# A change to a kernel

A Trainium2 kernel in raw Bass. Each change is traced through the code before it is run; then its result is given, and at the end why.

## The inputs

The reference program's inputs, by name, type and shape:

~~~text
x: float32 [8, 256, 256]
ctx_768: float32 [8, 256, 192]
g_xattn: float32 [2]
g_ffn: float32 [2]
L0_xattn_q_w: float32 [256, 256]
L0_xattn_q_b: float32 [256]
L0_xattn_kv_w: float32 [192, 512]
L0_xattn_kv_b: float32 [512]
L0_xattn_proj_w: float32 [256, 256]
L0_xattn_proj_b: float32 [256]
L0_ffn_gate_w: float32 [8, 256]
L0_ffn_correction_bias: float32 [8]
L0_ffn_Wg: float32 [8, 256, 128]
L0_ffn_Wu: float32 [8, 256, 128]
L0_ffn_Wd: float32 [8, 128, 256]
L0_ffn_Wg_s: float32 [256, 128]
L0_ffn_Wu_s: float32 [256, 128]
L0_ffn_Wd_s: float32 [128, 256]
L1_xattn_Wq: float32 [256, 256]
L1_xattn_bq: float32 [256]
L1_xattn_Wk: float32 [192, 256]
L1_xattn_bk: float32 [256]
L1_xattn_Wv: float32 [192, 256]
L1_xattn_bv: float32 [256]
L1_xattn_Wo: float32 [256, 256]
L1_xattn_bo: float32 [256]
L1_ffn_Wr: float32 [256, 8]
L1_ffn_br: float32 [8]
L1_ffn_W1: float32 [8, 256, 1024]
L1_ffn_b1: float32 [8, 1024]
L1_ffn_W2: float32 [8, 1024, 256]
L1_ffn_b2: float32 [8, 256]
~~~

## The kernel

This version passes the check below. Parts that the changes do not touch are left out, as marked.

~~~python
from contextlib import ExitStack
from functools import partial
from math import prod
import concourse.bass as bass
from concourse import mybir
F32 = mybir.dt.float32
F32R = mybir.dt.float32r
I32 = mybir.dt.int32
BF16 = mybir.dt.bfloat16
U32 = mybir.dt.uint32
ALU = mybir.AluOpType
ACT = mybir.ActivationFunctionType
AX = mybir.AxisListType.X
P = 128
LOG_P = 7
NB, S, D = 8, 256, 256
CTX = 192
H, HD = 16, 16
TT = S // P
NT = NB * TT
KC = D // P
E0, I0 = 8, 128
# ... lines 23 to 29 stand in the diff
NEG_INF = -1e9
STACK = 4 * HD
FULL = 96
ROWS = FULL + 2
PE_COLUMN = 0.42
PASSES = 4
PE_STRIP = 32
DVE_NS, DVE_COLUMN = 60, 1.04
ACT_NS, ACT_COLUMN = 50, 0.83
POOL_NS, POOL_COLUMN = 100, 1.3
SP_NS, SP_COLUMN = 60, 0.0
SIGNAL_NS = 150
DMA_START, DMA_END, DMA_BYTE = 1400, 900, 1 / 360
def columns(fn):
    return max((prod(v.shape[1:]) for v in (*fn.args, *fn.keywords.values()) if isinstance(v, bass.AP)), default=0)
class Queue:
# ... lines 46 to 48 left out
        self.eng, self.sem, self.ops, self.count, self.seen = eng, sem, [], 0, {}
        self.fixed, self.per_column, self.now = fixed, per_column, 0.0
    def wait(self, *marks):
        for mark in marks:
            if mark is None:
                continue
            sem, value = mark
            if self.seen.get(sem.name, 0) < value:
                self.seen[sem.name] = value
                self.ops.append(partial(self.eng.wait_ge, sem, value))
                self.now = max(self.now, when([mark]))
    def put(self, fn):
        self.ops.append(fn)
        self.now += self.cost(fn)
    def cost(self, fn):
        return self.fixed + self.per_column * columns(fn)
    def mark(self, fn):
        self.count += 1
        self.ops.append(lambda: fn().then_inc(self.sem, 1))
        self.now += self.cost(fn)
        self.due[self.sem.name, self.count] = self.now + SIGNAL_NS
        return (self.sem, self.count)
    def load(self, sem, fn):
        sem.total += 16
        self.ops.append(lambda: fn().then_inc(sem.sem, 16))
        self.now += self.fixed
        start = max(self.now + DMA_START, Queue.dma_free)
        ap = fn.args[0] if isinstance(fn, partial) else None
        Queue.dma_free = start + DMA_BYTE * (4 * prod(ap.shape) if ap is not None and isinstance(ap, bass.AP) else 0)
        self.due[sem.sem.name, sem.total] = Queue.dma_free + DMA_END
        return (sem.sem, sem.total)
# ... lines 80 to 82 left out
class TensorQueue(Queue):
    def cost(self, fn):
        out, weights = fn.args[0:2]
        n = prod(out.shape[1:]) * (PASSES if weights.dtype == F32 else 1)
        return self.fixed + self.per_column * n * (out.shape[0] / P if out.shape[0] == PE_STRIP else 1)
def when(marks):
    return max((Queue.due.get((m[0].name, m[1]), 0.0) for m in marks if m), default=0.0)
class DmaSem:
    def __init__(self, sem):
        self.sem, self.total = sem, 0
class Slot:
    def __init__(self, t):
        self.t, self.free, self.held, self.ready = t, [], False, None
    def release(self, *marks):
        self.free, self.held = list(marks), False
BUSY = "busy"
class Ring:
    def __init__(self, *tensors):
        self.slots = [Slot(t) for t in tensors]
    def take(self):
        while all(s.held for s in self.slots):
            yield BUSY
        slot = min((s for s in self.slots if not s.held), key=lambda s: when(s.free))
        slot.held = True
        return slot
    def grab(self):
        slot = min((s for s in self.slots if not s.held), key=lambda s: when(s.free))
        slot.held = True
        return slot
def weave(stages, clock):
    turn = {n: 0.0 for n in range(len(stages))}
    busy = set()
    while turn:
        n = min((n for n in turn if n not in busy), key=lambda n: max(turn[n], clock.now))
        marks = next(stages[n], None)
        if marks == BUSY:
            busy.add(n)
            continue
        if marks is None:
            del turn[n]
        else:
            turn[n] = when(marks)
        busy.clear()
def build(nc, a, out):
    es = ExitStack()
    tens = ExitStack()
    def sem(name):
        return es.enter_context(nc.semaphore(name))
    def sb(name, shape, dt=F32, scope=None):
        return (scope or es).enter_context(nc.sbuf_tensor(name, shape, dt))
    def dma_sem(name):
        return DmaSem(sem(name))
    PE = TensorQueue(nc.tensor, sem("pe_done"), 0, PE_COLUMN)
    DV = Queue(nc.vector, sem("dve_done"), DVE_NS, DVE_COLUMN)
    AC = Queue(nc.scalar, sem("act_done"), ACT_NS, ACT_COLUMN)
    PO = Queue(nc.gpsimd, sem("pool_done"), POOL_NS, POOL_COLUMN)
    SP = Queue(nc.sync, sem("sp_done"), SP_NS, SP_COLUMN)
# ... lines 140 to 145 left out
    xn1_dram = nc.dram_tensor("rows1", (NB * S + P, D + E1), F32).ap()
    banks = [es.enter_context(nc.psum_tensor(f"bank{i}", [P, 512], F32)) for i in range(8)]
    value_banks = Ring(banks[0])
    work_banks = Ring(*banks[1:8])
    x = sb("x", [P, NT, D])
    ident = sb("ident", [P, P])
    ones = sb("ones", [P, P])
    tg = sb("tg", [P, 4])
    zero_row = sb("zero_row", [P, D + E1])
    g_raw = sb("g_raw", [P, 4])
    norm_small = Ring(*[(sb(f"stats{i}", [P, TT, 6]), sb(f"moments{i}", [P, TT, 2]), sb(f"rstd{i}", [P, 4, TT]))
                        for i in range(3)])
    minus_half = sb("minus_half", [P, TT])
    before = sb("before", [P, 8, 8])
    after = sb("after", [P, 8, 8])
    keep_row = sb("keep_row", [P, 1], I32)
    mask = sb("mask", [P, NT, E1], BF16)
# ... lines 163 to 171 stand in the diff
    spare_row = sb("spare_row", [P, 1])
    tile_start = sb("tile_start", [P, TOPK1 * NT])
    row_no = sb("row_no", [P, 1])
    x_ready = [None] * NB
    wait_const = []
    def const(fn):
        PO.wait(*wait_const[-1:])
        m = PO.mark(fn)
        wait_const.append(m)
        return m
    const(partial(nc.gpsimd.memset, ident[:, :], 0.0))
    ident_ready = const(partial(nc.gpsimd.affine_select, out=ident[:, :], in_=ident[:, :], compare_op=ALU.not_equal,
                                                  fill=1.0, base=0, pattern=[[-1, P]], channel_multiplier=1))
# ... lines 185 to 187 left out
    SP.load(gates_in, partial(nc.sync.dma_start, g_raw[:, 0:2], a["g_xattn"].partition_broadcast(P)))
    m = SP.load(gates_in, partial(nc.sync.dma_start, g_raw[:, 2:4], a["g_ffn"].partition_broadcast(P)))
# ... lines 190 to 192 left out
    def sba(name, shape, dt=F32):
        return sb(name, shape, dt, A)
    x_in = [dma_sem(f"x_in{b}") for b in range(NB)]
    def load_x(b):
        m = SP.load(x_in[b], partial(nc.sync.dma_start,
# ... lines 198 to 200 left out
    for i, slot in enumerate(ctx_tok.slots):
        slot.sem = dma_sem(f"ctx_in{i}")
# ... lines 203 to 210 left out
    def load_attention_weights(l):
# ... lines 212 to 230 left out
        ):
            columns = src is q_col or src is k_col
            m = SP.load(attn_w_in[l], partial(nc.sync.dma_start,
                dst, src, allow_slow_non_contiguous=columns))
        attn_w_loaded[l] = m
    def scale_queries(l):
        DV.wait(attn_w_loaded[l])
        DV.mark(partial(nc.vector.tensor_scalar, qkb[l][:, 0, :], qkb[l][:, 0, :], QSCALE, None, ALU.mult))
        attn_w_ready[l] = DV.mark(partial(nc.vector.tensor_scalar, wq[l][:, :, :], wq[l][:, :, :], QSCALE, None, ALU.mult))
    def load_ctx(b):
        slot = yield from ctx_tok.take()
        SP.wait(*slot.free)
        slot.ready = SP.load(slot.sem, partial(nc.sync.dma_start,
            slot.t[:, :, :], a["ctx_768"][b].rearrange("(t p) d -> p t d", p=P)))
        return slot
# ... lines 246 to 257 left out
    for k in range(KC):
        rows = slice(k * P, k * P + P)
        for t, w, shared in ((w_gate0, a["L0_ffn_Wg"], a["L0_ffn_Wg_s"]), (w_up0, a["L0_ffn_Wu"], a["L0_ffn_Wu_s"])):
            loads0.append((t[:, k, 0:E0, :], w[:, rows, :].rearrange("e p i -> p e i")))
            loads0.append((t[:, k, E0, :], shared[rows, :]))
    loads0.append((w_down0[:, 0:E0, :], a["L0_ffn_Wd"].rearrange("e i d -> i e d")))
    loads0.append((w_down0[:, E0, :], a["L0_ffn_Wd_s"]))
    def load_experts0():
        nonlocal ffn0_w
        for dst, src in loads0:
            ffn0_w = SP.load(ffn0_in, partial(nc.sync.dma_start, dst, src))
# ... lines 269 to 274 left out
    for i, slot in enumerate(ctxT.slots):
        slot.sem = dma_sem(f"ctxT_in{i}")
    split = Ring(*[(sba(f"hi{i}", [P, KC, S], F32R), sba(f"lo{i}", [P, KC, S], F32R)) for i in range(2)])
# ... lines 278 to 283 left out
    for i, slot in enumerate(lower.slots):
        slot.sem = dma_sem(f"lower_in{i}")
# ... lines 286 to 310 left out
    for half in range(2):
        m = const(partial(nc.gpsimd.affine_select, out=cw_sel_f[:, :], in_=cw_sel_f[:, :], compare_op=ALU.not_equal,
                          fill=1.0, base=-half * E0, pattern=[[-1, E0]], channel_multiplier=1))
    DV.wait(m)
    cw_sel_ready = DV.mark(partial(nc.vector.tensor_copy, cw_sel[:, :], cw_sel_f[:, :]))
    const(partial(nc.gpsimd.memset, before[:, :, :], 1.0))
    const(partial(nc.gpsimd.affine_select, out=before[:, :, :], in_=before[:, :, :], compare_op=ALU.is_gt, fill=0.0,
                                    base=0, pattern=[[1, 8], [-1, 8]], channel_multiplier=0))
    const(partial(nc.gpsimd.memset, after[:, :, :], 1.0))
    order_ready = const(partial(nc.gpsimd.affine_select, out=after[:, :, :], in_=after[:, :, :], compare_op=ALU.is_gt,
                                                  fill=0.0, base=0, pattern=[[-1, 8], [1, 8]],
                                                  channel_multiplier=0))
    const(partial(nc.gpsimd.memset, tri[:, :], 1.0))
    const(partial(nc.gpsimd.affine_select, out=tri[:, :], in_=tri[:, :], compare_op=ALU.is_gt, fill=0.0,
# ... lines 325 to 333 stand in the diff
        (spare_row[:, :], [[0, 1]], NB * S + 1, 1),
        (tile_start[:, :], [[0, TOPK1], [P, NT]], 0, 0),
        (row_no[:, :], [[0, 1]], 1, 1),
    ):
        no_ready = const(partial(nc.gpsimd.iota, t, pattern, base=base, channel_multiplier=by_partition,
                                 allow_small_or_imprecise_dtypes=True))
    def dv(fn, *waits):
        DV.wait(*waits)
        return DV.mark(fn)
    finished = set()
    def until(*names):
        while not finished.issuperset(names):
            yield BUSY
    def layer_norm(b, slot_n, slot_t):
# ... lines 348 to 356 left out
        PO.wait(m_mom, half_ready)
        m = PO.mark(partial(nc.gpsimd.tensor_scalar, r[:, 0, :], moments[:, :, 1], EPS, None, ALU.add))
        for fn in (
            partial(nc.gpsimd.tensor_tensor, r[:, 1, :], r[:, 0, :], minus_half[:, :], ALU.pow),
            partial(nc.gpsimd.tensor_tensor, r[:, 2, :], r[:, 1, :], r[:, 1, :], ALU.mult),
            partial(nc.gpsimd.tensor_tensor, r[:, 2, :], r[:, 2, :], r[:, 0, :], ALU.mult),
            partial(nc.gpsimd.tensor_scalar, r[:, 2, :], r[:, 2, :], -0.5, 1.5, ALU.mult, ALU.add),
            partial(nc.gpsimd.tensor_tensor, r[:, 3, :], r[:, 1, :], r[:, 2, :], ALU.mult),
        ):
            PO.wait(m)
            m = PO.mark(fn)
        yield [m, *slot_n.free]
        DV.wait(m, *slot_n.free)
        for t in range(TT):
            m_n = DV.mark(partial(nc.vector.tensor_scalar,
                slot_n.t[:, t, :], x[:, TT * b + t, :], moments[:, t, 0:1], r[:, 3, t:t + 1],
                ALU.subtract, ALU.mult))
        s.release(m_n)
        slot_n.ready = m_n
        yield [m_n]
        bank = yield from work_banks.take()
        PE.wait(m_n, ident_ready, *bank.free)
        for k in range(KC):
            for t in range(TT):
                o = k * S + t * P
                tr = partial(nc.tensor.transpose,
                    bank.t[:, o:o + P], slot_n.t[:, t, k * P:k * P + P], ident[:, :])
                m = PE.mark(tr) if (k, t) == (KC - 1, TT - 1) else PE.put(tr)
# ... lines 385 to 387 left out
        slot_t.ready = AC.mark(partial(nc.scalar.activation,
            slot_t.t[:, :, :].rearrange("p k s -> p (k s)"), bank.t[:, :], ACT.Copy))
# ... lines 390 to 403 left out
    def context(b, l):
        cT = yield from ctxT.take()
        if l == 0:
            slot = yield from load_ctx(b)
            yield [slot.ready]
            bank = yield from work_banks.take()
            PE.wait(slot.ready, ident_ready, *bank.free)
            for t in range(TT):
                PE.put(partial(nc.tensor.transpose, bank.t[:, t * P:t * P + P], slot.t[:, t, 0:P], ident[:, :]))
            for t in range(TT):
                tr = partial(nc.tensor.transpose, bank.t[0:CTX - P, S + t * P:S + t * P + P],
                                                slot.t[:, t, P:CTX], ident[:, :])
                m = PE.mark(tr) if t == TT - 1 else PE.put(tr)
            slot.release(m)
# ... lines 418 to 427 left out
        else:
            yield [ctxT_stored[b], *cT.free]
            SP.wait(ctxT_stored[b], *cT.free)
            SP.load(cT.sem, partial(nc.sync.dma_start, cT.t[:, 0, :], ctxT_dram[b, 0]))
            cT.ready = SP.load(cT.sem, partial(nc.sync.dma_start,
# ... lines 433 to 435 left out
    def hi_lo(b, l, which, source, weights, rows):
        yield [source.ready, attn_w_ready[l]]
        bank = yield from work_banks.take()
        PE.wait(source.ready, attn_w_ready[l], *bank.free)
        for mt in range(KC):
            for n, (k, r) in enumerate(rows):
                mm = partial(nc.tensor.matmul,
# ... lines 443 to 453 left out
        for mt in range(KC):
            m_h = AC.mark(partial(nc.scalar.activation, hs[:, mt, :], bank.t[:, mt * S:mt * S + S], ACT.Identity,
                                  bias=qkb[l][:, which, mt:mt + 1]))
        yield [m_h]
        DV.wait(m_h, *s.free)
        for mt in range(KC):
            m_l = DV.mark(partial(nc.vector.scalar_tensor_tensor, ls[:, mt, :], bank.t[:, mt * S:mt * S + S],
# ... lines 461 to 464 left out
        SP.wait(m_h, m_l)
        for part, t in enumerate((hs, ls)):
# ... lines 467 to 469 left out
        if l == 1:
            scratch = yield from clipped.take()
            lo_flat = ls[:, :, :].bitcast(F32).rearrange("p k s -> p (k s)")
            AC.wait(m_l, *scratch.free)
# ... lines 474 to 483 left out
        for blk in range(STACK // HD):
            part = (blk // 2) if which == 0 else (blk % 2)
# ... lines 486 to 496 left out
    def queries(b, l):
# ... lines 498 to 501 left out
        xT = yield from xnT.take()
# ... lines 503 to 505 left out
    def value_rows(b, l):
        yield from until(("k product", b, l), *([("value rows", b - 1, l)] if b else []))
        cT = contexts[b, l]
        bank = yield from work_banks.take()
        PE.wait(cT.ready, attn_w_ready[l], *bank.free)
        for kt in range(2):
            for k, r in CTX_CHUNKS:
                mm = partial(nc.tensor.matmul,
# ... lines 514 to 522 left out
        v.ready = DV.mark(partial(nc.vector.tensor_tensor,
            v.t[:, :, :, 0:HD], bank.t[:, :].rearrange("p (k h d) -> p k h d", k=2, d=HD),
            vb[l][:, :].rearrange("p (h d) -> p h d", d=HD).unsqueeze(1).broadcast_to([P, 2, H, HD]), ALU.add))
        bank.release(v.ready)
        finished.add(("value rows", b, l))
        if l == 1:
# ... lines 529 to 531 left out
            for kt in range(2):
                mm = partial(nc.tensor.matmul, bank.t[0:32, 0:D].rearrange("p (h d) -> p h d", d=HD),
# ... lines 534 to 544 left out
    def maxima(b, l):
# ... lines 546 to 549 left out
        for h in range(H + 1):
            yield [sq.ready, sk.ready]
            if h < H:
                bank = yield from work_banks.take()
                PE.wait(sq.ready, sk.ready, *bank.free)
                for t in range(TT):
                    mm = partial(nc.tensor.matmul, bank.t[:, t * S:t * S + S], sq.t[0:FULL, h, t * P:t * P + P],
# ... lines 557 to 570 left out
        m_h = DV.mark(partial(nc.vector.tensor_scalar, sh.t[:, 0, :].bitcast(F32R), flat, -1.0, None, ALU.mult))
        m_b = DV.mark(partial(nc.vector.tensor_scalar, sh.t[:, 2, :], flat, -1.0, -CLAMP, ALU.mult, ALU.add))
        m_l = dv(partial(nc.vector.scalar_tensor_tensor, sh.t[:, 1, :].bitcast(F32R), flat, -1.0, sh.t[:, 0, :],
# ... lines 574 to 576 left out
        bank = yield from work_banks.take()
        PE.wait(m_l, m_b, *bank.free)
# ... lines 579 to 598 left out
    def attend(b, l):
# ... lines 600 to 604 left out
        def load_lower(h):
# ... lines 606 to 608 left out
            low.ready = SP.load(low.sem, partial(nc.sync.dma_start,
# ... lines 610 to 616 left out
        for h in range(H + 2):
            if h < H:
# ... lines 619 to 625 left out
                for kt in range(2):
                    mm = partial(nc.tensor.matmul,
# ... lines 628 to 651 left out
            if len(exps) > 1 or h >= H and exps:
# ... lines 653 to 657 left out
                c, half = hv % 4, (hv // 4) % 2
                PE.wait(p.ready, v.ready)
                for kt in range(2):
                    mm = partial(nc.tensor.matmul, vbank.t[32 * c:32 * c + 32, half * S:half * S + S],
# ... lines 662 to 668 left out
        sq.free = sk.free = v.free = [m]
# ... lines 670 to 672 left out
    def value_out(b, l, pair):
# ... lines 674 to 681 left out
        bank = yield from work_banks.take()
        PE.wait(m, *bank.free)
        for t in range(TT):
            for g in range(2):
                o = (t * 2 + g) * P
                tr = partial(nc.tensor.transpose, bank.t[:, o:o + P], w.t[:, g, t * P:t * P + P], ident[:, :])
# ... lines 688 to 699 left out
        o.ready = m
        finished.add(("normal", b, l, pair))
    def output(b, l):
# ... lines 703 to 705 left out
        bank = yield from work_banks.take()
        PE.wait(o.ready, *bank.free)
        for k in range(KC):
            for t in range(TT):
                c = k * S + t * P
                tr = partial(nc.tensor.transpose, bank.t[:, c:c + P], o.t[:, t, k * P:k * P + P], ident[:, :])
# ... lines 712 to 719 left out
        bank = yield from work_banks.take()
        PE.wait(m, *bank.free)
        for t in range(TT):
            for k in range(KC):
                mm = partial(nc.tensor.matmul,
# ... lines 725 to 755 left out
    def rank_of(values_ap, ranks, n, m):
# ... lines 757 to 762 left out
        m1 = DV.mark(partial(nc.vector.tensor_tensor, pa, j, i, ALU.is_ge))
        m2 = DV.mark(partial(nc.vector.tensor_tensor, pb, j, i, ALU.is_gt))
        m1 = dv(partial(nc.vector.tensor_tensor, pa, pa, bef, ALU.mult), m1)
        m2 = dv(partial(nc.vector.tensor_tensor, pb, pb, aft, ALU.mult), m2)
        m1 = dv(partial(nc.vector.tensor_tensor, pa, pa, pb, ALU.add), m1, m2)
        m = dv(partial(nc.vector.tensor_reduce, ranks, pa, AX, ALU.add), m1)
        pairs.free = [m]
        return m
    gate_wT_ready = []
    def transpose_gate():
        yield [ffn0_w]
        bank = yield from work_banks.take()
        PE.wait(ffn0_w, ident_ready, *bank.free)
        for k in range(KC):
            tr = partial(nc.tensor.transpose, bank.t[:, k * E0:k * E0 + E0], gate_rows[:, k * P:k * P + P],
# ... lines 778 to 785 left out
    def experts0(b):
        yield from until(("output", b, 0), *([("routed0", b - 1)] if b else []))
        slot_n = yield from xn.take()
        xT = yield from xnT.take()
# ... lines 790 to 794 left out
        bank = yield from work_banks.take()
        PE.wait(xT.ready, *gate_wT_ready, *bank.free)
        for t in range(TT):
            for k in range(KC):
                mm = partial(nc.tensor.matmul,
# ... lines 800 to 831 left out
        hl = yield from cw_hl.take()
# ... lines 833 to 837 left out
        bank = yield from work_banks.take()
        PE.wait(m, *bank.free)
        for t in range(TT):
            tr = partial(nc.tensor.transpose, bank.t[0:2 * E0, t * P:t * P + P], hl.t[:, t, :], ident[:, :])
# ... lines 842 to 846 left out
        cw.ready = AC.mark(partial(nc.scalar.activation, cw.t[:, :], bank.t[0:2 * E0, 0:S], ACT.Copy))
# ... lines 848 to 851 left out
        order = [E0] + list(range(E0))
        hiddens = []
        for n in range(E0 + 2):
            if n <= E0:
# ... lines 856 to 858 left out
                for half, w in enumerate((w_gate0, w_up0)):
                    for k in range(KC):
                        mm = partial(nc.tensor.matmul,
# ... lines 862 to 868 left out
            if hiddens:
# ... lines 870 to 872 left out
                for t in range(TT):
                    mm = partial(nc.tensor.matmul,
# ... lines 875 to 917 left out
    def guard():
# ... lines 919 to 923 left out
        bank = yield from work_banks.take()
# ... lines 925 to 937 left out
        bank = yield from work_banks.take()
        PE.wait(m, *bank.free)
        for k in range(KC):
            tr = partial(nc.tensor.transpose, bank.t[:, k * NB:k * NB + NB], vm[:, k * P:k * P + P],
# ... lines 942 to 949 left out
        bank = yield from work_banks.take()
        PE.wait(m, *bank.free)
        for k in range(KC):
            mm = partial(nc.tensor.matmul, bank.t[0:NB, 0:D], vmT[:, k, :], wo[1][:, k, :], start=k == 0, stop=k == 1)
# ... lines 954 to 962 left out
        for slot in (*xn1.slots, *z_in.slots, *alt_row.slots):
            slot.free = [experts0_done[-1]]
        finished.add("guard")
    WIDE = D + E1
# ... lines 967 to 974 left out
    for i, slot in enumerate(z_in.slots):
        slot.sem = dma_sem(f"z_in{i}")
# ... lines 977 to 996 left out
    def finish(b):
# ... lines 998 to 1001 left out
        SP.load(z.sem, partial(nc.sync.dma_start, z.t[:, :, :], z_dram[b].rearrange("(t p) d -> p t d", p=P)))
        m = SP.load(z.sem, partial(nc.sync.dma_start, alt.t, zalt_dram[b].partition_broadcast(P)))
# ... lines 1004 to 1019 left out
        n.free = wide_rows.free
        xT = yield from xnT.take()
        yield from layer_norm(b, n, xT)
        yield [xT.ready]
        bank = yield from work_banks.take()
        PE.wait(xT.ready, router_w, *bank.free)
        for t in range(TT):
            for k in range(KC):
                mm = partial(nc.tensor.matmul,
                    bank.t[:, t * E1:t * E1 + E1], xT.t[:, k, t * P:t * P + P], wr[:, k, :],
                    start=k == 0, stop=k == KC - 1)
                m = PE.mark(mm) if (t, k) == (TT - 1, KC - 1) else PE.put(mm)
        xT.release(m)
        rt = yield from route1.take()
        row = lambda i: rt.t[:, i, :, :]
        wide = lambda ap: ap.broadcast_to([P, TT, E1])
        yield [m, *rt.free]
        lg = row(0)
        m = dv(partial(nc.vector.tensor_tensor,
            lg, bank.t[:, 0:TT * E1].rearrange("p (t e) -> p t e", t=TT),
            br[:, :].unsqueeze(1).broadcast_to([P, TT, E1]), ALU.add), m, router_w, *rt.free)
# ... lines 1041 to 1044 left out
        m_mask = dv(partial(nc.vector.tensor_scalar, mask[:, tiles, :], row(1), TOPK1 - 0.5, None, ALU.is_lt), m_rank)
        DV.wait(m_rank)
        for r in range(TOPK1):
            m_pick = DV.mark(partial(nc.vector.tensor_scalar, picks[:, r, tiles, :], row(1), float(r), None, ALU.is_equal))
        m_max = dv(partial(nc.vector.tensor_reduce, row(7)[:, :, 0], lg, AX, ALU.max))
        m = dv(partial(nc.vector.tensor_tensor, row(2), lg, mask[:, tiles, :], ALU.mult), m_mask)
        m1 = dv(partial(nc.vector.tensor_scalar, row(3), mask[:, tiles, :], -NEG_INF, NEG_INF, ALU.mult, ALU.add), m_mask)
        m = dv(partial(nc.vector.tensor_tensor, row(2), row(2), row(3), ALU.add), m, m1)
        m = dv(partial(nc.vector.tensor_tensor, row(2), row(2), wide(row(7)[:, :, 0:1]), ALU.subtract), m, m_max)
# ... lines 1054 to 1056 left out
        if b == 0:
            prefix["bank"] = yield from work_banks.take()
            PE.wait(*prefix["bank"].free)
        else:
            yield from until(("counted", b - 1))
        counts = prefix["bank"]
        PE.wait(m_mask, tri_ready)
        for t in range(TT * b, TT * b + TT):
            PE.put(partial(nc.tensor.matmul, counts.t[:, t * E1:t * E1 + E1], tri[:, :], mask[:, t, :],
                           start=t == 0, stop=False, skip_group_check=True))
            later = NT - 1 - t
            if later:
                PE.put(partial(nc.tensor.matmul,
                    counts.t[:, (t + 1) * E1:NT * E1].rearrange("p (t e) -> p t e", e=E1), ones_bf[:, :],
                    mask[:, t:t + 1, :].broadcast_to([P, later, E1]), start=False, stop=False, skip_group_check=True))
            counts.ready = PE.mark(partial(nc.tensor.matmul, counts.t[:, NT * E1:NT * E1 + E1], ones_bf[:, :],
                                           mask[:, t, :], start=False, stop=t == NT - 1, skip_group_check=True))
        finished.add(("counted", b))
        yield [m]
        m = dv(partial(nc.vector.tensor_reduce, row(7)[:, :, 1], row(3), AX, ALU.add), m)
        m = dv(partial(nc.vector.reciprocal, row(7)[:, :, 2], row(7)[:, :, 1]), m)
        m = dv(partial(nc.vector.tensor_scalar, row(7)[:, :, 3], row(7)[:, :, 2], tg[:, 3:4], None, ALU.mult), m)
        m = dv(partial(nc.vector.tensor_tensor, row(4), row(3), wide(row(7)[:, :, 3:4]), ALU.mult), m)
        m = dv(partial(nc.vector.tensor_tensor, wide_rows.t[:, :, D:WIDE], row(4), mask[:, tiles, :], ALU.mult), m)
# ... lines 1081 to 1084 left out
        rows_written.append(SP.load(xn1_out[b], partial(nc.sync.dma_start,
            xn1_dram[b * S:b * S + S, :].rearrange("(t p) d -> p t d", p=P), wide_rows.t[:, :, :])))
        wide_rows.release(rows_written[-1], *n.free)
    def later_loads():
        yield from until(("stacking", 0, 0, 0))
        load_experts0()
        yield from until(("maxima", 0, 0))
# ... lines 1092 to 1094 left out
        finished.add("weights 1")
        yield from until(("experts0", 0))
        load_router()
    stages = [later_loads()]
    for b in range(NB):
        for l in range(2):
            stages += [output(b, l), value_out(b, l, 1), value_out(b, l, 0), attend(b, l), maxima(b, l),
                       queries(b, l), keys(b, l), value_rows(b, l)]
    stages += [experts0(b) for b in range(NB)]
    stages += [guard()] + [finish(b) for b in range(NB)]
    weave(stages, PE)
    m_counts = prefix["bank"].ready
    counts_bank = prefix["bank"]
    tail = [(q.sem, q.count) for q in (PE, DV, AC, PO)] + rows_written
    tens.close()
    for q in (PE, DV, AC, PO, SP):
        q.wait(*tail)
    b1 = sb("b1", [E1, H1])
    b2 = sb("b2", [E1, D])
# ... lines 1114 to 1144 stand in the diff
    counts_bank.release(m)
    m = dv(partial(nc.vector.tensor_tensor, slots_pick[:, :, :, :], picks[:, :, :, :],
                   slots_all[:, :, :].unsqueeze(1).broadcast_to([P, TOPK1, NT, E1]), ALU.mult), m)
    m = dv(partial(nc.vector.tensor_reduce, slot_f[:, :], slots_pick[:, :, :, :].rearrange("p r t e -> p (r t) e"),
                   AX, ALU.add), m)
# ... lines 1150 to 1167 stand in the diff
    m = dv(partial(nc.vector.tensor_tensor, ended[:, :, :], block_no[:, :, :],
                                     c(3).unsqueeze(1).broadcast_to([P, BLOCKS, E1]), ALU.is_ge), m_end, no_ready)
    m = dv(partial(nc.vector.tensor_reduce, block_e[:, :], ended[:, :, :], AX, ALU.add), m)
    m_be = dv(partial(nc.vector.tensor_scalar, block_e[:, :], block_e[:, :], E1 - 1.0, None, ALU.min), m)
    block_ready = dv(partial(nc.vector.tensor_copy, block_i[:, :], block_e[:, :]), m_be)
    onehot = sb("onehot", [P, BLOCKS, E1])
    onehotT = sb("onehotT", [P, BLOCKS])
    b1_all = sb("b1_all", [P, JH, BLOCKS])
    onehotT_ready = dv(partial(nc.vector.tensor_scalar, onehotT[:, :], block_e[:, :], part_no[:, 0:1], None,
                                                 ALU.is_equal), m_be, no_ready)
    onehot_ready = dv(partial(nc.vector.tensor_tensor, onehot[:, :, :],
        expert_row[:, :].unsqueeze(1).broadcast_to([P, BLOCKS, E1]),
        block_e[:, :].unsqueeze(2).broadcast_to([P, BLOCKS, E1]), ALU.is_equal), m_be, no_ready)
    b1_bank = work_banks.grab()
    PE.wait(biases, onehotT_ready, *b1_bank.free)
    for j in range(JH):
        mm = partial(nc.tensor.matmul, b1_bank.t[:, j * BLOCKS:j * BLOCKS + BLOCKS], b1[:, j * P:j * P + P],
                     onehotT[0:E1, :], start=True, stop=True)
        m_b1 = PE.mark(mm) if j == JH - 1 else PE.put(mm)
    AC.wait(m_b1)
    b1_ready = AC.mark(partial(nc.scalar.activation, b1_all[:, :, :].rearrange("p j b -> p (j b)"),
# ... lines 1189 to 1343 stand in the diff
        SP.play()
    @block.tensor
    def _(_engine):
        PE.play()
    @block.vector
    def _(_engine):
        DV.play()
    @block.scalar
    def _(_engine):
        AC.play()
    @block.gpsimd
    def _(_engine):
        PO.play()
    es.close()
def kernel(**inputs):
# ... lines 1359 to 1363 left out
    for name, value in inputs.items():
        v = np.ascontiguousarray(value)
        arrays[f"in_{name}"] = v
        aps[name] = nc.dram_tensor(f"in_{name}", v.shape, mybir.dt.from_np(v.dtype), kind="ExternalInput").ap()
    out = nc.dram_tensor("out_x", (NB * S + P, D), F32, kind="ExternalOutput").ap()
# ... lines 1369 to 1371 left out
~~~

## The check

Each version is built for the chip and then run in the instruction-level simulator with its race detector on. The run must end, and the outputs must be finite and agree with the reference within bounds. A version can fail by a data race, a semaphore race, a deadlock, NaN or inf, wrong values, a read of memory that it has not written, or a refusal by the build. The simulator fills memory that was never written with NaN and refuses most reads of bytes that still belong to an earlier tile.

## Change 1, to the kernel above

~~~diff
--- before.py
+++ after.py
@@ -23,7 +23,10 @@
 NG, TKG, TOPK0 = 4, 2, 4
 E1, H1, TOPK1 = 8, 1024, 2
 JH = H1 // P
-BLOCKS = NB * S * TOPK1 // P + E1 - 1
+SLOTS = 256
+BT = SLOTS // P
+BLOCKS = NB * S * TOPK1 // SLOTS + E1 - 1
+COLS = BLOCKS * BT
 CLAMP = 10000.0
 EPS = 1e-5
 QSCALE = HD ** -0.5
@@ -163,9 +166,9 @@
     picks = sb("picks", [P, TOPK1, NT, E1])
     tri = sb("tri", [P, P], BF16)
     ones_bf = sb("ones_bf", [P, P], BF16)
-    steps = sb("steps", [P, E1, NB * S // P])
+    steps = sb("steps", [P, E1, NB * S // SLOTS])
     block_no = sb("block_no", [P, BLOCKS, E1])
-    block_row = sb("block_row", [P, BLOCKS])
+    column_row = sb("column_row", [P, COLS])
     place_row = sb("place_row", [P, P])
     expert_row = sb("expert_row", [P, E1])
     part_no = sb("part_no", [P, 1])
@@ -325,9 +328,9 @@
                   base=0, pattern=[[1, P]], channel_multiplier=-1))
     tri_ready = const(partial(nc.gpsimd.memset, ones_bf[:, :], 1.0))
     for t, pattern, base, by_partition in (
-        (steps[:, :, :], [[0, E1], [P, NB * S // P]], 0, 0),
+        (steps[:, :, :], [[0, E1], [SLOTS, NB * S // SLOTS]], 0, 0),
         (block_no[:, :, :], [[1, BLOCKS], [0, E1]], 0, 0),
-        (block_row[:, :], [[1, BLOCKS]], 0, 0),
+        (column_row[:, :], [[1, COLS]], 0, 0),
         (place_row[:, :], [[1, P]], 0, 0),
         (expert_row[:, :], [[1, E1]], 0, 0),
         (part_no[:, :], [[0, 1]], 0, 1),
@@ -1114,31 +1117,28 @@
     biases_in = dma_sem("biases_in")
     SP.load(biases_in, partial(nc.sync.dma_start, b1[:, :], a["L1_ffn_b1"]))
     biases = SP.load(biases_in, partial(nc.sync.dma_start, b2[:, :], a["L1_ffn_b2"]))
-    W1S = 3
-    w1 = Ring(*[sb(f"w1_{i}", [P, KC, H1]) for i in range(W1S)])
-    w2 = Ring(*[sb(f"w2_{i}", [P, JH, D]) for i in range(W1S)])
     PICKS = TOPK1 * NT
     cnt = sb("cnt", [P, 6, E1])
     c = lambda i: cnt[:, i, :]
-    over = sb("over", [P, E1, NB * S // P])
+    over = sb("over", [P, E1, NB * S // SLOTS])
     cum = sb("cum", [P, E1, E1])
     m = dv(partial(nc.vector.tensor_copy, c(0), counts_bank.t[:, NT * E1:NT * E1 + E1]), m_counts)
-    m = dv(partial(nc.vector.tensor_tensor, over[:, :, :], c(0).unsqueeze(2).broadcast_to([P, E1, NB * S // P]),
+    m = dv(partial(nc.vector.tensor_tensor, over[:, :, :], c(0).unsqueeze(2).broadcast_to([P, E1, NB * S // SLOTS]),
                    steps[:, :, :], ALU.is_gt), m, no_ready)
     m = dv(partial(nc.vector.tensor_reduce, c(1), over[:, :, :], AX, ALU.add), m)
     m = dv(partial(nc.vector.tensor_tensor, cum[:, :, :], before[:, :, :], c(1).unsqueeze(1).broadcast_to([P, E1, E1]),
                                      ALU.mult), m)
     m = dv(partial(nc.vector.tensor_reduce, c(2), cum[:, :, :], AX, ALU.add), m)
-    m_first = dv(partial(nc.vector.tensor_scalar, c(4), c(2), float(P), None, ALU.mult), m)
+    m_first = dv(partial(nc.vector.tensor_scalar, c(4), c(2), float(SLOTS), None, ALU.mult), m)
     m_end = dv(partial(nc.vector.tensor_tensor, c(3), c(2), c(1), ALU.add), m)
     slots_all = sb("slots_all", [P, NT, E1])
     slots_pick = sb("slots_pick", [P, TOPK1, NT, E1])
     slot_f = sb("slot_f", [P, PICKS])
     slot_i = sb("slot_i", [P, 3, PICKS], I32)
-    place_block = sb("place_block", [P, 2, PICKS])
+    place_tile = sb("place_tile", [P, 2, PICKS])
     at_place = sb("at_place", [P, PICKS, P], BF16)
-    in_block = sb("in_block", [P, PICKS, BLOCKS])
-    in_block_no = sb("in_block_no", [P, PICKS, 2, BLOCKS], BF16)
+    in_tile = sb("in_tile", [P, PICKS, COLS])
+    in_tile_no = sb("in_tile_no", [P, PICKS, 2, COLS], BF16)
     m = dv(partial(nc.vector.tensor_tensor, slots_all[:, :, :],
         counts_bank.t[:, 0:NT * E1].rearrange("p (t e) -> p t e", e=E1),
         c(4).unsqueeze(1).broadcast_to([P, NT, E1]), ALU.add), m_first)
@@ -1150,18 +1150,18 @@
     m = dv(partial(nc.vector.tensor_copy, slot_i[:, 0, :], slot_f[:, :]), m)
     m1 = dv(partial(nc.vector.tensor_scalar, slot_i[:, 1, :], slot_i[:, 0, :], P - 1, None, ALU.bitwise_and), m)
     m2 = dv(partial(nc.vector.tensor_scalar, slot_i[:, 2, :], slot_i[:, 0, :], LOG_P, None, ALU.logical_shift_right), m)
-    m_split = dv(partial(nc.vector.tensor_copy, place_block[:, :, :], slot_i[:, 1:3, :]), m1, m2)
-    m = dv(partial(nc.vector.tensor_tensor, in_block[:, :, :],
-                   place_block[:, 1, :].unsqueeze(2).broadcast_to([P, PICKS, BLOCKS]),
-                   block_row[:, :].unsqueeze(1).broadcast_to([P, PICKS, BLOCKS]), ALU.is_equal), m_split, no_ready)
+    m_split = dv(partial(nc.vector.tensor_copy, place_tile[:, :, :], slot_i[:, 1:3, :]), m1, m2)
+    m = dv(partial(nc.vector.tensor_tensor, in_tile[:, :, :],
+                   place_tile[:, 1, :].unsqueeze(2).broadcast_to([P, PICKS, COLS]),
+                   column_row[:, :].unsqueeze(1).broadcast_to([P, PICKS, COLS]), ALU.is_equal), m_split, no_ready)
     m_in = m
     PO.wait(m)
-    m0 = PO.mark(partial(nc.gpsimd.tensor_tensor, in_block_no[:, :, 0, :], in_block[:, :, :],
-                         tile_start[:, :].unsqueeze(2).broadcast_to([P, PICKS, BLOCKS]), ALU.mult))
+    m0 = PO.mark(partial(nc.gpsimd.tensor_tensor, in_tile_no[:, :, 0, :], in_tile[:, :, :],
+                         tile_start[:, :].unsqueeze(2).broadcast_to([P, PICKS, COLS]), ALU.mult))
     AC.wait(m)
-    m1 = AC.mark(partial(nc.scalar.activation, in_block_no[:, :, 1, :], in_block[:, :, :], ACT.Copy,
+    m1 = AC.mark(partial(nc.scalar.activation, in_tile_no[:, :, 1, :], in_tile[:, :, :], ACT.Copy,
                          scale=row_no[:, 0:1]))
-    in_block_ready = [m0, m1]
+    in_tile_ready = [m0, m1]
     ended = sb("ended", [P, BLOCKS, E1])
     block_e = sb("block_e", [P, BLOCKS])
     block_i = sb("block_i", [P, BLOCKS], I32)
@@ -1189,155 +1189,194 @@
                                b1_bank.t[:, 0:JH * BLOCKS], ACT.Copy))
     b1_bank.release(b1_ready)
     bank = work_banks.grab()
-    PE.wait(*in_block_ready, *bank.free)
+    PE.wait(*in_tile_ready, *bank.free)
     QUARTER = PICKS // 4
     for q in range(4):
         part = slice(q * QUARTER, (q + 1) * QUARTER)
         m = dv(partial(nc.vector.tensor_tensor, at_place[:, part, :],
-                       place_block[:, 0, part].unsqueeze(2).broadcast_to([P, QUARTER, P]),
+                       place_tile[:, 0, part].unsqueeze(2).broadcast_to([P, QUARTER, P]),
                        place_row[:, :].unsqueeze(1).broadcast_to([P, QUARTER, P]), ALU.is_equal), m_split, no_ready)
         PE.wait(m)
         for i in range(q * QUARTER, (q + 1) * QUARTER):
-            mm = partial(nc.tensor.matmul, bank.t[:, 0:2 * BLOCKS], at_place[:, i, :],
-                         in_block_no[:, i, :, :].rearrange("p a b -> p (a b)"), start=i == 0, stop=i == PICKS - 1)
+            mm = partial(nc.tensor.matmul, bank.t[:, 0:2 * COLS], at_place[:, i, :],
+                         in_tile_no[:, i, :, :].rearrange("p a b -> p (a b)"), start=i == 0, stop=i == PICKS - 1)
             m_tok = PE.mark(mm) if i == PICKS - 1 else PE.put(mm)
-    tok = sb("tok", [P, 3, BLOCKS])
-    token_i = sb("token_i", [P, BLOCKS], I32)
-    spare = dv(partial(nc.vector.tensor_scalar, tok[:, 0, :], bank.t[:, BLOCKS:2 * BLOCKS], 0.0, spare_row[:, 0:1],
+    tok = sb("tok", [P, 3, COLS])
+    token_i = sb("token_i", [P, COLS], I32)
+    spare = dv(partial(nc.vector.tensor_scalar, tok[:, 0, :], bank.t[:, COLS:2 * COLS], 0.0, spare_row[:, 0:1],
                        ALU.is_equal, ALU.mult), m_tok, no_ready)
-    m = dv(partial(nc.vector.tensor_copy, tok[:, 1, :], bank.t[:, 0:BLOCKS]), m_tok)
-    m = dv(partial(nc.vector.scalar_tensor_tensor, tok[:, 2, :], bank.t[:, BLOCKS:2 * BLOCKS], -1.0, tok[:, 1, :],
+    m = dv(partial(nc.vector.tensor_copy, tok[:, 1, :], bank.t[:, 0:COLS]), m_tok)
+    m = dv(partial(nc.vector.scalar_tensor_tensor, tok[:, 2, :], bank.t[:, COLS:2 * COLS], -1.0, tok[:, 1, :],
                    ALU.add, ALU.add), m)
     bank.release(m)
     tokens_ready = dv(partial(nc.vector.tensor_tensor, token_i[:, :], tok[:, 2, :], tok[:, 0, :], ALU.add), m, spare)
-    W_AHEAD = W1S - 1
-    for i, slot in enumerate(w2.slots):
+    raw_w = Ring(*[(sb(f"w1_{i}", [P, KC, H1]), sb(f"w2_{i}", [P, JH, D])) for i in range(2)])
+    for i, slot in enumerate(raw_w.slots):
         slot.sem = dma_sem(f"w_in{i}")
-    xs_in = Ring(*[sb(f"xs_in{i}", [P, WIDE]) for i in range(4)])
+    split_w = Ring(*[tuple(sb(f"{name}_{i}", shape, F32R) for name, shape in (
+        ("w1_hi", [P, KC, H1]), ("w1_lo", [P, KC, H1]), ("w2_hi", [P, JH, D]), ("w2_lo", [P, JH, D])))
+        for i in range(2)])
+    xs_in = Ring(*[sb(f"xs_in{i}", [P, BT, WIDE]) for i in range(3)])
     for i, slot in enumerate(xs_in.slots):
         slot.sem = dma_sem(f"xs_in{i}")
-    xsT = Ring(*[sb(f"xsT{i}", [P, KC, P]) for i in range(2)])
-    hT = Ring(*[sb(f"hT{i}", [P, JH, P]) for i in range(2)])
-    ysb = Ring(*[sb(f"ysb{i}", [P, D]) for i in range(3)])
-    own = Ring(*[sb(f"own{i}", [P, 2, E1]) for i in range(3)])
+    xs_split = Ring(*[(sb(f"xs_hi{i}", [P, KC, SLOTS], F32R), sb(f"xs_lo{i}", [P, KC, SLOTS], F32R)) for i in range(2)])
+    hidden1 = Ring(*[(sb(f"h_hi{i}", [P, JH, SLOTS], F32R), sb(f"h_lo{i}", [P, JH, SLOTS], F32R)) for i in range(2)])
+    relu = Ring(*[sb(f"relu{i}", [P, 2, SLOTS]) for i in range(3)])
+    ysb = Ring(*[sb(f"ysb{i}", [P, BT, D]) for i in range(2)])
+    own = Ring(*[sb(f"own{i}", [P, 2, BT, E1]) for i in range(3)])
     added = dma_sem("added")
-    last = [m for s in (*value_banks.slots, *work_banks.slots) for m in s.free]
-    PE.wait(*last)
-    AC.wait(*last)
-    DV.wait(*last)
-    h_banks = Ring(*[banks[i] for i in range(4)])
-    y_banks = Ring(*banks[4:6])
-    t_banks = Ring(*banks[6:8])
-    weights = {}
-    def load_weights(i):
-        a1, a2 = w1.grab(), w2.grab()
-        SP.wait(block_ready, *a1.free, *a2.free)
+    work_banks.slots += value_banks.slots
+    rows_of, weights_of, hidden_of, y_of = {}, {}, {}, {}
+    def block_weights(i):
+        yield from until(*([("weights", i - 1)] if i else []))
+        raw = yield from raw_w.take()
+        a1, a2 = raw.t
+        yield raw.free
+        SP.wait(block_ready, *raw.free)
         def start():
             no = nc.sync.value_load(block_i[0:1, i:i + 1], min_val=0, max_val=E1 - 1)
-            nc.sync.dma_start(a1.t[:, :, :], a["L1_ffn_W1"][bass.ds(no, 1)].rearrange("e (k p) n -> p (e k) n", p=P))\
-                .then_inc(a2.sem.sem, 16)
-            return nc.sync.dma_start(a2.t[:, :, :],
+            nc.sync.dma_start(a1[:, :, :], a["L1_ffn_W1"][bass.ds(no, 1)].rearrange("e (k p) n -> p (e k) n", p=P))\
+                .then_inc(raw.sem.sem, 16)
+            return nc.sync.dma_start(a2[:, :, :],
                                a["L1_ffn_W2"][bass.ds(no, 1)].rearrange("e (j p) n -> p (e j) n", p=P))
-        a2.sem.total += 16
-        weights[i] = (a1, a2, SP.load(a2.sem, start))
-    xs_slots = {}
-    def load_slots(i):
-        s = xs_in.grab()
+        raw.sem.total += 16
+        raw.ready = SP.load(raw.sem, start)
+        finished.add(("weights", i))
+        w = yield from split_w.take()
+        h1, l1, h2, l2 = w.t
+        yield [raw.ready, *w.free]
+        AC.wait(raw.ready, *w.free)
+        m1 = AC.mark(partial(nc.scalar.activation, h1[:, :, :], a1[:, :, :], ACT.Copy))
+        yield [m1]
+        DV.wait(raw.ready, m1, *w.free)
+        m_l1 = DV.mark(partial(nc.vector.tensor_tensor, l1[:, :, :], a1[:, :, :], h1[:, :, :].bitcast(F32), ALU.subtract))
+        m2 = AC.mark(partial(nc.scalar.activation, h2[:, :, :], a2[:, :, :], ACT.Copy))
+        yield [m2]
+        PO.wait(raw.ready, m2, *w.free)
+        m_l2 = PO.mark(partial(nc.gpsimd.tensor_tensor, l2[:, :, :], a2[:, :, :], h2[:, :, :].bitcast(F32), ALU.subtract))
+        raw.release(m_l1, m_l2)
+        w.ready = [m1, m_l1, m2, m_l2]
+        weights_of[i] = w
+        finished.add(("split", i))
+    def block_rows(i):
+        yield from until(*([("rows", i - 1)] if i else []))
+        s = yield from xs_in.take()
+        yield s.free
         PO.wait(tokens_ready, *rows_written, *s.free)
-        s.ready = PO.load(s.sem, partial(nc.gpsimd.indirect_dma_start, s.t[:, :], None, xn1_dram[:, :],
-            bass.IndirectOffsetOnAxis(ap=token_i[:, i:i + 1].bitcast(U32), axis=0)))
-        xs_slots[i] = s
-    def turn(i):
-        s, xT, bank, w = xs_slots.pop(i), xsT.grab(), t_banks.grab(), own.grab()
+        for t in range(BT):
+            s.ready = PO.load(s.sem, partial(nc.gpsimd.indirect_dma_start, s.t[:, t, :], None, xn1_dram[:, :],
+                bass.IndirectOffsetOnAxis(ap=token_i[:, BT * i + t:BT * i + t + 1].bitcast(U32), axis=0)))
+        finished.add(("rows", i))
+        x_hl = yield from xs_split.take()
+        w = yield from own.take()
+        yield [s.ready]
+        bank = yield from work_banks.take()
         PE.wait(s.ready, *bank.free)
         for k in range(KC):
-            tr = partial(nc.tensor.transpose, bank.t[:, k * P:k * P + P], s.t[:, k * P:k * P + P], ident[:, :])
-            m_t = PE.mark(tr) if k else PE.put(tr)
-        AC.wait(m_t, *xT.free)
-        m = AC.mark(partial(nc.scalar.activation, xT.t[:, :, :].rearrange("p k s -> p (k s)"), bank.t[:, 0:KC * P],
-                                           ACT.Copy))
-        bank.release(m)
-        xT.ready = m
-        m = dv(partial(nc.vector.tensor_tensor, w.t[:, 0, :], s.t[:, D:WIDE], onehot[:, i, :], ALU.mult),
-               s.ready, onehot_ready, *w.free)
-        w.ready = dv(partial(nc.vector.tensor_reduce, w.t[:, 1, 0:1], w.t[:, 0, :], AX, ALU.add), m)
+            for t in range(BT):
+                o = k * SLOTS + t * P
+                tr = partial(nc.tensor.transpose, bank.t[:, o:o + P], s.t[:, t, k * P:k * P + P], ident[:, :])
+                m_t = PE.mark(tr) if (k, t) == (KC - 1, BT - 1) else PE.put(tr)
+        yield [m_t, *x_hl.free]
+        xh, xl = (t[:, :, :].rearrange("p k s -> p (k s)") for t in x_hl.t)
+        AC.wait(m_t, *x_hl.free)
+        m_h = AC.mark(partial(nc.scalar.activation, xh, bank.t[:, :], ACT.Copy))
+        yield [m_h]
+        DV.wait(m_h, *x_hl.free)
+        m_l = DV.mark(partial(nc.vector.tensor_tensor, xl, bank.t[:, :], xh.bitcast(F32), ALU.subtract))
+        bank.release(m_l)
+        m = dv(partial(nc.vector.tensor_tensor, w.t[:, 0, :, :], s.t[:, :, D:WIDE],
+                       onehot[:, i:i + 1, :].broadcast_to([P, BT, E1]), ALU.mult), s.ready, onehot_ready, *w.free)
+        w.ready = dv(partial(nc.vector.tensor_reduce, w.t[:, 1, :, 0], w.t[:, 0, :, :], AX, ALU.add), m)
         s.release(m_t, m)
-        return xT, w
-    def up(i, xT):
-        a1, _, w_ready_ = weights[i]
-        hb, h = (h_banks.grab(), h_banks.grab()), hT.grab()
-        for half in range(2):
-            PE.wait(xT.ready, w_ready_, *hb[half].free)
-            for j in range(half * JH // 2, (half + 1) * JH // 2):
-                o = (j % (JH // 2)) * P
-                for k in range(KC):
-                    mm = partial(nc.tensor.matmul,
-                        hb[half].t[:, o:o + P], a1.t[:, k, j * P:j * P + P], xT.t[:, k, :], start=k == 0,
-                        stop=k == KC - 1)
-                    m = PE.mark(mm) if k == KC - 1 and j % (JH // 2) == JH // 2 - 1 else PE.put(mm)
-            q = AC if half == 0 else DV
-            q.wait(m, b1_ready, *h.free)
-            for j in range(half * JH // 2, (half + 1) * JH // 2):
-                o = (j % (JH // 2)) * P
-                if q is AC:
-                    mh = q.mark(partial(nc.scalar.activation,
-                        h.t[:, j, :], hb[half].t[:, o:o + P], ACT.Relu, bias=b1_all[:, j, i:i + 1]))
-                else:
-                    mh = q.mark(partial(nc.vector.tensor_scalar,
-                        h.t[:, j, :], hb[half].t[:, o:o + P], b1_all[:, j, i:i + 1], 0.0, ALU.add, ALU.max))
-            hb[half].release(mh)
-            h.ready = (h.ready if half else []) + [mh]
-        xT.release(m)
-        a1.release(m)
-        return h
-    def down(i, h, w):
-        _, a2, w_ready_ = weights.pop(i)
-        bank, y = y_banks.grab(), ysb.grab()
-        PE.wait(onehotT_ready, biases, w_ready_, *bank.free)
-        PE.put(partial(nc.tensor.matmul, bank.t[:, 0:D], onehotT[0:E1, i:i + 1].broadcast_to([E1, P]), b2[:, :],
-                                  start=True, stop=False))
-        PE.wait(*h.ready)
+        x_hl.ready = [m_h, m_l]
+        rows_of[i] = (x_hl, w)
+        finished.add(("turned", i))
+    def up(i):
+        yield from until(("split", i), ("turned", i), *([("up", i - 1)] if i else []))
+        h = yield from hidden1.take()
+        hh, hl = h.t
+        w, (x_hl, _) = weights_of[i], rows_of[i]
+        (h1, l1), (xh, xl) = w.t[0:2], x_hl.t
+        h.ready = []
+        yield [*w.ready, *x_hl.ready]
+        for pair in range(JH // 2):
+            bank = yield from work_banks.take()
+            PE.wait(*w.ready[0:2], *x_hl.ready, *bank.free)
+            for half in range(2):
+                j = 2 * pair + half
+                products = [(wt, xt, k) for k in range(KC) for wt, xt in ((h1, xh), (h1, xl), (l1, xh))]
+                for n, (wt, xt, k) in enumerate(products):
+                    mm = partial(nc.tensor.matmul, bank.t[:, half * SLOTS:half * SLOTS + SLOTS],
+                                 wt[:, k, j * P:j * P + P], xt[:, k, :], start=n == 0, stop=n == len(products) - 1)
+                    m = PE.mark(mm) if half and n == len(products) - 1 else PE.put(mm)
+            r = yield from relu.take()
+            yield [m, *r.free]
+            AC.wait(m, b1_ready, *r.free, *h.free)
+            for half in range(2):
+                j = 2 * pair + half
+                m_r = AC.mark(partial(nc.scalar.activation, r.t[:, half, :], bank.t[:, half * SLOTS:half * SLOTS + SLOTS],
+                                      ACT.Relu, bias=b1_all[:, j, i:i + 1]))
+            bank.release(m_r)
+            AC.wait(m_r)
+            m_h = AC.mark(partial(nc.scalar.activation, hh[:, 2 * pair:2 * pair + 2, :], r.t[:, :, :], ACT.Copy))
+            yield [m_h]
+            DV.wait(m_h, *h.free)
+            m_l = DV.mark(partial(nc.vector.tensor_tensor, hl[:, 2 * pair:2 * pair + 2, :], r.t[:, :, :],
+                                  hh[:, 2 * pair:2 * pair + 2, :].bitcast(F32), ALU.subtract))
+            r.release(m_l)
+            h.ready += [m_h, m_l]
+        x_hl.release(m)
+        hidden_of[i] = h
+        finished.add(("up", i))
+    def down(i):
+        yield from until(("up", i), *([("down", i - 1)] if i else []))
+        h, w, own_w = hidden_of[i], weights_of[i], rows_of[i][1]
+        (hh, hl), (h2, l2) = h.t, w.t[2:4]
+        bank = yield from work_banks.take()
+        y = yield from ysb.take()
+        PE.wait(onehotT_ready, biases, *bank.free)
+        for t in range(BT):
+            PE.put(partial(nc.tensor.matmul, bank.t[:, t * D:t * D + D], onehotT[0:E1, i:i + 1].broadcast_to([E1, P]),
+                           b2[:, :], start=t == 0, stop=False, skip_group_check=True))
         for j in range(JH):
-            mm = partial(nc.tensor.matmul, bank.t[:, 0:D], h.t[:, j, :], a2.t[:, j, :], start=False,
-                                         stop=j == JH - 1)
-            m = PE.mark(mm) if j == JH - 1 else PE.put(mm)
+            if j % 2 == 0:
+                yield h.ready[j:j + 2]
+                PE.wait(*h.ready[j:j + 2], *w.ready[2:4])
+            for t in range(BT):
+                for n, (ht, wt) in enumerate(((hh, h2), (hh, l2), (hl, h2))):
+                    mm = partial(nc.tensor.matmul, bank.t[:, t * D:t * D + D], ht[:, j, t * P:t * P + P], wt[:, j, :],
+                                 start=False, stop=j == JH - 1 and n == 2, skip_group_check=True)
+                    m = PE.mark(mm) if (j, t, n) == (JH - 1, BT - 1, 2) else PE.put(mm)
         h.release(m)
-        a2.release(m)
-        DV.wait(m, w.ready, *y.free)
-        m = DV.mark(partial(nc.vector.tensor_scalar, y.t[:, :], bank.t[:, 0:D], w.t[:, 1, 0:1], None, ALU.mult))
-        bank.release(m)
         w.release(m)
-        y.ready = m
-        return y
-    def add(i, y):
-        PO.wait(y.ready, (added.sem, added.total) if i else None)
-        m = PO.load(added, partial(nc.gpsimd.indirect_dma_start, out[:, :],
-            bass.IndirectOffsetOnAxis(ap=token_i[:, i:i + 1].bitcast(U32), axis=0), y.t[:, :], None,
-            compute_op=ALU.add))
+        yield [m, *y.free]
+        DV.wait(m, own_w.ready, *y.free)
+        for t in range(BT):
+            y.ready = DV.mark(partial(nc.vector.tensor_scalar, y.t[:, t, :], bank.t[:, t * D:t * D + D],
+                                      own_w.t[:, 1, t, 0:1], None, ALU.mult))
+        bank.release(y.ready)
+        own_w.release(y.ready)
+        y_of[i] = y
+        finished.add(("down", i))
+    def add(i):
+        yield from until(("down", i), *([("add", i - 1)] if i else []))
+        y = y_of[i]
+        yield [y.ready]
+        for t in range(BT):
+            before_this = (added.sem, added.total) if added.total else None
+            yield [before_this]
+            PO.wait(y.ready, before_this)
+            m = PO.load(added, partial(nc.gpsimd.indirect_dma_start, out[:, :],
+                bass.IndirectOffsetOnAxis(ap=token_i[:, BT * i + t:BT * i + t + 1].bitcast(U32), axis=0),
+                y.t[:, t, :], None, compute_op=ALU.add))
         y.release(m)
-        return m
-    for i in range(W_AHEAD):
-        load_weights(i)
-    SLOTS_AHEAD = 3
-    for i in range(SLOTS_AHEAD):
-        load_slots(i)
-    SP.wait(xs_slots[1].ready)
-    turned = {0: turn(0)}
-    held = None
+        finished.add(("add", i))
+    stages = []
     for i in range(BLOCKS):
-        if i + SLOTS_AHEAD < BLOCKS:
-            load_slots(i + SLOTS_AHEAD)
-        if i + 1 < BLOCKS:
-            turned[i + 1] = turn(i + 1)
-        xT, w = turned.pop(i)
-        h = up(i, xT)
-        if held is not None:
-            done = add(held[0], down(*held))
-        if i + W_AHEAD < BLOCKS:
-            load_weights(i + W_AHEAD)
-        held = (i, h, w)
-    done = add(held[0], down(*held))
-    SP.wait(done)
+        stages += [add(i), block_rows(i), down(i), up(i), block_weights(i)]
+    weave(stages, PE)
+    SP.wait((added.sem, added.total))
     block = es.enter_context(nc.Block())
     @block.sync
     def _(_engine):
~~~

### Trace

1. Hunks in order.
- Constants: `SLOTS`=256, `BT`=2, `BLOCKS`=4096/256+7=23 (was 39), `COLS`=46.
- `steps` and `over` become [P,8,8]; `column_row` [P,46] replaces `block_row`; the iota patterns follow.
- `c(4)` is scaled by 256; `in_tile`, `in_tile_no`, `tok`, `token_i` are 46 wide; the token matmul writes 92 columns.
- New rings: `raw_w`(2), `split_w`(2, F32R), `xs_in`(3), `xs_split`(2), `hidden1`(2), `relu`(3), `ysb`(2), `own`(3).
- The `last` waits and `h_banks`/`y_banks`/`t_banks` go; `work_banks` gains bank 0.
- Five generators per block run under `weave`; `SP.wait(xs_slots[1].ready)` goes; SP ends on `added.total`.

2. Routing. `steps` holds 0, 256, …, 1792, so `c(1)` is ceil(count/256): count 513 gives 3, count 2048 gives 8. The counts sum to 4096, so at most 16+7=23 blocks exist. The largest slot is 5887, and 5887>>7=45<46. Block i owns columns 2i and 2i+1, which is what `token_i[:, BT * i + t ...]` reads; the last is 45. `tile_start` (multiples of 128 up to 1920) and `row_no` (1..128) are exact in bf16. Widths 92 and 8·23=184 fit a 512-column bank.

3. SBUF bytes per partition after `tens.close()`.
- Rings: 32768 (`raw_w`) + 65536 (`split_w`) + 6336 (`xs_in`) + 8192 (`xs_split`) + 32768 (`hidden1`) + 6144 (`relu`) + 4096 (`ysb`) + 384 (`own`) = 156224.
- Routing: `b1` 4096, `b2` 1024, `cnt` 192, `over` 256, `cum` 256, `slots_all` 512, `slots_pick` 1024, `slot_f` 128, `slot_i` 384, `place_tile` 256, `at_place` 8192, `in_tile` 5888, `in_tile_no` 5888, `ended` 736, `block_e` 92, `block_i` 92, `onehot` 736, `onehotT` 92, `b1_all` 736, `tok` 552, `token_i` 184 = 31316.
- Persistent: `x` 16384, `ident` and `ones` 1024, `zero_row` 1056, `norm_small` 288, `before` and `after` 512, `mask` 256, `picks` 1024, `tri` and `ones_bf` 512, `steps` 256, `block_no` 736, `column_row` 184, `place_row` 512, `tile_start` 128, small ones 88 = 22960.
- Total 210500. The Trainium skill, "SBUF — State Buffer", gives 224 KiB less a 16 KiB scratch, about 208 KiB. That leaves about 2,300 bytes before padding.
Any further `sb` tensor in the left-out lines is not visible. The printed tensors fit, narrowly.

4. Do the removed `last` waits leave a bank unguarded? They were needed because the old rings made fresh `Slot`s with empty `free`. The new code keeps the old slots: `counts_bank.release(m)`, `b1_bank.release(b1_ready)` and `bank.release(m)` stay in force, and all three new takers run `PE.wait(..., *bank.free)`. Bank 0's earlier users fall under `q.wait(*tail)`. The removed SP wait guarded no shared bytes.

5. `block_weights`. `raw.sem.total += 16` plus `SP.load` give 32 per use: slot 0 is waited at 32, then 64, always for both DMAs. A reload waits `raw.free` = (`m_l1`, `m_l2`). `m_l1` waited for `m1` (ACT read of `a1`) and `m_l2` for `m2` (ACT read of `a2`), so all four readers are finished. ACT, DVE and Pool each wait `*w.free` before writing `h1`/`h2`, `l1`, `l2`. That mark is the last matmul of `down`. The Trainium skill, "PSUM — Partial Sum Buffer", states that matmuls start and complete in program order, so it also covers the reads in `up`.

6. Operands. The Pool `tensor_tensor` touches `l2`, `a2`, `h2`, all SBUF. Its output dtype is F32R; on that dtype as a Pool output the Trainium skill does not say, so this point stays open. The DVE subtract into `xl` has one PSUM input and one SBUF input, within the limit of one. Every matmul writes 256 columns; each F32R product pairs two F32R operands.

7. `block_rows`. Two gathers share `s.sem`, and the only wait is on the second total (32, 64, …), which needs both complete. The next pair waits `s.free` = (`m_t`, `m`), both of which waited `s.ready`. Transposes land at o = 0, 128, 256, 384, so `bank.t[:, :]` is fully written and matches `"p (k s)"`. ACT reads the bank first; DVE reads it only after `DV.wait(m_h, ...)`, so two engines never meet in it. `w.t[:, 1, :, 0]` is written by the reduce, and `down` reads exactly `[:, 1, t, 0:1]`.

8. `up`. Six products per half, `start=n == 0`. The start of half 1 clears the bank's written-bits after half 0 has ended, and leaves its data. `AC.wait(m_r)` orders the Relu writes before the copy that reads `r`. DVE waits `m_h`; `r.release(m_l)` covers both readers. Both writers of `hh`/`hl` wait `*h.free`. `h.ready` has 8 entries; j=0 takes [0:2] for pair 0, j=6 takes [6:8] for pair 3, the pair that wrote `hh[:, 6:8]`.

9. `down`: two groups open in one bank. t=0 has `start=True`, which clears the bits of the whole bank on all four quadrants (128 output partitions) and writes columns 0:256. t=1 has `start=False`, finds columns 256:512 clear and overwrites. The 48 later matmuls accumulate on disjoint columns. This is the single-first-matmul idiom of the same PSUM page. Numerically hi·hi + hi·lo + lo·hi drops only lo·lo. DVE waits `m`, `own_w.ready`, `*y.free` before scaling.

10. `add`. Each scatter waits for the full previous total: none, 16, 32, …, 720; the end value is 46·16=736, which SP awaits. `add(i)` waits `("add", i - 1)`, so `before_this` cannot go stale across its yield. Within one scatter the tokens of one expert are distinct, and empty places map to 2049+p−1 = 2048+p, distinct and below 2176 rows. `y.release(m)` is the second scatter, issued after the first completed.

11. Deadlock. Every wait names a mark already emitted, so the queues form no cycle. Can `weave` run out of runnable stages? `block_rows(i)` holds `xs_split` while waiting for `own`, which `down(i-3)` frees without needing block i. `down` holds a bank while waiting for `ysb`, which `add` frees with no slot of its own. `up` and `down` are serial, and at most two `block_rows` hold `xs_split`, so at most four of the banks are held. Contenders for `split_w` and `xs_split` tie on `clock.now` or carry later release times for later blocks, so the lower block is served first. `yield raw.free` with `[]` is not `None` and keeps the stage alive.

12. No printed line yields a race, an unwritten read or wrong values. Two open points would both show at build: the SBUF margin of about 2,300 bytes and the F32R output on Pool; neither is shown to fail. The riskiest new access is the second bias matmul in `down` onto a reused bank, closed by `start=t == 0`. The version is expected to pass.

Verdict before the run: it passes the check (chance of passing: 58 in 100).

### Result

The version passed the check.

## Why change 1 passed

A near version failed with a data race:

~~~text
RaceCondition: Single-core race (core 0)
READ(out_x) without proper synchronization with prior op WRITE(out_x) that updates added to 176, but this READ only waited on added >= 160. Both are SDMA packets (numbered per (queue, engine) ring, over the whole run, in the order their producers registered them): prior is packet #32 on SWDGE queue 0 (qPoolDynamic) engine 0; current is packet #33 on SWDGE queue 0 (qPoolDynamic) engine 0: same ring (engine 0), but no packet from #32 up to (not including) #33 carries DMB, and a bit on the later packet itself orders nothing before it. Remedy: DMB on the earlier packet (or one between them) if the [cut]
[cut]
~~~

From that version to this one:

~~~diff
--- before.py
+++ after.py
@@ -1363,8 +1363,9 @@
         yield from until(("down", i), *([("add", i - 1)] if i else []))
         y = y_of[i]
-        before_this = (added.sem, added.total) if i else None
-        yield [y.ready, before_this]
-        PO.wait(y.ready, before_this)
+        yield [y.ready]
         for t in range(BT):
+            before_this = (added.sem, added.total) if added.total else None
+            yield [before_this]
+            PO.wait(y.ready, before_this)
             m = PO.load(added, partial(nc.gpsimd.indirect_dma_start, out[:, :],
                 bass.IndirectOffsetOnAxis(ap=token_i[:, BT * i + t:BT * i + t + 1].bitcast(U32), axis=0),
~~~

The weakest place is `add`. With `BT`=2, each block issues two `compute_op=ALU.add` scatters into `out`, and each reads its rows before writing them. The Trainium skill, "DMA: Bandwidth & Descriptors", gives the rule: an accumulating DMA beside another access of the same bytes can lose a write, a shared queue is not a substitute for the wait, and the issuer must wait for the earlier DMA's semaphore.

The lines that keep it are `before_this = (added.sem, added.total) if added.total else None` and `PO.wait(y.ready, before_this)` inside `for t in range(BT)`: scatter n waits for 16·n, up to 720. The kernel before the change had one scatter per block, so one wait per block sufficed.

The near version waited once per block. In block 5 both scatters waited for 160, and the first raises `added` to 176, as the message reports: the second scatter read `out_x` unordered against the first one's write.

The message names no rows. Real tokens are distinct within a block, so the shared bytes are likely spare rows 2048+p, where place p is empty in both columns; that would explain why blocks 0 to 4 raised nothing. Harm to real rows on the chip: not run. The message offers DMB as remedy; the skill page leaves barrier bits to the descriptor generators and gives authors the semaphore.

The trace in hindsight. The forecast was right. Step 10 decided it: waits of 16 to 720 and the end value 736 recount correctly, though it never said that two scatters of one block can share spare rows. Step 12 ranked the bias matmul as riskiest; the near run points at the scatters.

Step 6 is false in "Every matmul writes 256 columns": that holds for `up` and `down`; the token matmul writes 92 and the `b1` matmuls 23.

Step 3's sum (210500) recounts correctly over the printed tensors, and its margin of about 2,300 bytes depended on left-out lines, as the step said; step 4's claim on bank 0 follows from the printed `q.wait(*tail)`; step 11's "the lower block is served first" was argued loosely. The pass settles the SBUF margin, the build's acceptance of an F32R output on Pool, and the `weave` order; on the chip, not run.

To carry over. When a change splits one accumulating scatter into several in a loop, check that each waits for the full semaphore count of the one before it, and count padding rows as shared destinations.
